# A change to a kernel

A Trainium2 kernel in raw Bass. Each change is traced through the code before it is run; then its result is given, and at the end why.

## The inputs

From the reference program:

~~~python
kernel_name = 'mk_decoder_postln_d2_seqx_r8_7a09f6'
~~~

The reference program's inputs, by name, type and shape:

~~~text
x: float32 [64, 64, 128]
ctx_1024: float32 [64, 64, 128]
mask_BxS2_bk0: bool [64, 64]
L0_attn_w_qkv: float32 [128, 384]
L0_attn_w_proj: float32 [128, 128]
L0_attn_b_proj: float32 [128]
L0_xattn_Wq: float32 [128, 128]
L0_xattn_Wk: float32 [128, 128]
L0_xattn_Wv: float32 [128, 128]
L0_xattn_Wo: float32 [128, 128]
L0_xattn_bo: float32 [128]
L0_ffn_fast_b: float32 [16, 16]
L0_ffn_w_fc: float32 [512, 128]
L0_ffn_w_proj: float32 [128, 512]
L0_ffn_u: float32 [512, 16]
L0_ffn_v: float32 [16, 128]
L0_ffn_gate: float32 []
L1_attn_Wq: float32 [128, 2048]
L1_attn_Wk: float32 [128, 2048]
L1_attn_Wv: float32 [128, 2048]
L1_attn_Wo: float32 [1024, 128]
L1_attn_lq1: float32 [64]
L1_attn_lk1: float32 [64]
L1_attn_lq2: float32 [64]
L1_attn_lk2: float32 [64]
L1_xattn_g1: float32 [128]
L1_xattn_b1: float32 [128]
L1_xattn_g2: float32 [128]
L1_xattn_b2: float32 [128]
L1_xattn_Wq: float32 [128, 1024]
L1_xattn_Wkv: float32 [128, 2048]
L1_xattn_Wout: float32 [1024, 128]
L1_ffn_router_w: float32 [128, 8]
L1_ffn_w1: float32 [8, 128, 512]
L1_ffn_b1: float32 [8, 512]
L1_ffn_w2: float32 [8, 512, 128]
L1_ffn_b2: float32 [8, 128]
~~~

## The kernel

This version passes the check below. Parts that the changes do not touch are left out, as marked.

~~~python
from contextlib import ExitStack
import concourse.bass as bass
from concourse import mybir
F32 = mybir.dt.float32
BF16 = mybir.dt.bfloat16
I32 = mybir.dt.int32
U8 = mybir.dt.uint8
U32 = mybir.dt.uint32
ALU = mybir.AluOpType
ACT = mybir.ActivationFunctionType
AX = mybir.AxisListType
P = 128
B, S, D = 64, 64, 128
NPAIR = B * S // P
NI = 2 * NPAIR
H0, HD0 = 16, 8
# ... lines 17 to 23 left out
VW = 2 * HD0 + 2
LAMBDA = 0.8
def wait(eng, sem, count):
    if not isinstance(count, int) or count > 0:
        eng.wait_ge(sem, count)
# ... lines 29 to 33 left out
        self.psum = ctx.enter_context(nc.psum_tensor("bank", [P, 8, 512], F32))
        self.bank = [self.psum[:, n, :] for n in range(8)]
# ... lines 36 to 44 left out
    def sb(self, name, shape, dt=F32, ctx=None):
        side = "right" if ctx in self.right else "left"
        return (ctx or self.ctx).enter_context(self.nc.sbuf_tensor(name, shape, dt, side=side))
    def sem(self, name, ctx=None):
        ctx = ctx or self.ctx
        handle = self.nc.alloc_semaphore(name)
        if ctx not in self.sems:
            self.sems[ctx] = []
            ctx.callback(self.give_back, ctx)
        self.sems[ctx].append(handle)
        return handle
# ... lines 56 to 59 left out
    def __init__(self, core, ctx, tag, parts, later=()):
        self.loaded, self.all, self.parts = core.sem(f"{tag}_loaded"), 16 * len(parts), []
        self.later_loaded = core.sem(f"{tag}_later_loaded") if later else None
        self.tile = {}
        for n, (name, shape, source, view) in enumerate(parts + list(later)):
            if name not in self.tile:
                self.tile[name] = core.sb(f"{tag}_{name}", shape, F32, ctx)
            self.parts.append((view(self.tile[name]), source, self.loaded if n < len(parts) else self.later_loaded))
    def transfers(self):
        return self.parts
    def start(self, eng, first=0, end=None):
        for tile, source, loaded in self.transfers()[first:end]:
            eng.dma_start(tile, source).then_inc(loaded, 16)
def low_head_loads(core, ctx, tag, w_q, w_k, w_v, w_o, bias):
    parts = [("raw", [P, 4, P], w, lambda t, n=n: t[:, n, :]) for n, w in enumerate((w_q, w_k, w_v, w_o))]
    return EarlyLoads(core, ctx, tag, parts, [("bias_rows", [P, D], bcast_rows(bias), lambda t: t[:, :])])
class Constants:
    def __init__(self, core, ctx):
        self.core, self.nc = core, core.nc
        self.zeroed, self.ident_done = core.sem("const_zeroed", ctx), core.sem("const_ident_done", ctx)
        self.causal_done, self.bf16_done = core.sem("const_causal_done", ctx), core.sem("const_bf16_done", ctx)
    def vector(self, dve):
        core, nc = self.core, self.nc
        nc.vector.memset(core.ident[:, :], 0.0).then_inc(self.zeroed, 1)
        nc.vector.memset(core.causal[:, :], 0.0).then_inc(self.zeroed, 1)
        nc.vector.memset(core.eps_pow[:, :], -0.5).then_inc(self.zeroed, 1)
        nc.vector.memset(core.eps[:, :], EPS).then_inc(self.zeroed, 1)
    def vector_bf16(self, dve):
        dve.wait_ge(self.ident_done, 1)
        self.nc.vector.tensor_copy(self.core.identb[:, :], self.core.ident[:, :]).then_inc(self.bf16_done, 1)
    def gpsimd(self, pool):
        core, nc = self.core, self.nc
        pool.wait_ge(self.zeroed, 4)
        nc.gpsimd.affine_select(out=core.ident[:, :], in_=core.ident[:, :], compare_op=ALU.not_equal,
                                fill=1.0, base=0, pattern=[[-1, P]], channel_multiplier=1).then_inc(self.ident_done, 1)
        for b in range(2):
            half = core.causal[b * S:(b + 1) * S, :]
            pool.wait_ge(self.ident_done, 1)
            wait(pool, self.causal_done, b)
            nc.gpsimd.affine_select(out=half, in_=half, compare_op=ALU.is_ge, fill=NEG, base=0,
                                    pattern=[[-1, S]], channel_multiplier=1).then_inc(self.causal_done, 1)
class CausalHalves:
    def __init__(self, core, ctx, tag):
        L = S // 2
        self.left = core.sb(f"{tag}_mask_left", [P, 2, 2, 2, L], BF16, ctx)
        self.right = core.sb(f"{tag}_mask_right", [P, 2, L], BF16, ctx)
        self.is_last = core.sb(f"{tag}_mask_is_last", [P, 1], F32, ctx)
        self.bar_last = core.sb(f"{tag}_mask_bar_last", [P, 1], F32, ctx)
        self.not_last = core.sb(f"{tag}_mask_not_last", [P, 1], F32, ctx)
        self.filled = core.sem(f"{tag}_mask_filled", ctx)
    def fill(self, core, nc, dve):
        L = S // 2
        ends = core.ident[:, :].rearrange("p (q l) -> p q l", l=L)[:, :, L - 1]
        nc.vector.tensor_reduce(self.is_last[:, :], ends, AX.X, ALU.add).then_inc(self.filled, 1)
        nc.vector.memset(self.left[:, 0, :, 1, :], 0.0).then_inc(self.filled, 1)
        for q in range(4):
            at, s = slice(L * q, L * (q + 1)), L * (q % 2)
            same, tri = core.identb[at, None, at].to_broadcast([L, 2, L]), core.causal[at, s:s + L]
            nc.vector.tensor_copy(self.left[at, 0, :, 0, :], same).then_inc(self.filled, 1)
            nc.vector.tensor_copy(self.left[at, 1, :, 1, :], same).then_inc(self.filled, 1)
            nc.vector.tensor_copy(self.right[at, 0, :], tri).then_inc(self.filled, 1)
        dve.wait_ge(self.filled, 14)
        nc.vector.tensor_copy(self.left[:, 1, :, 0, :], self.is_last[:, :, None].to_broadcast([P, 2, L])).then_inc(self.filled, 1)
        nc.vector.tensor_scalar(self.not_last[:, :], self.is_last[:, :], -1.0, 1.0, ALU.mult, ALU.add).then_inc(self.filled, 1)
        nc.vector.tensor_scalar(self.bar_last[:, :], self.is_last[:, :], NEG, None, ALU.mult).then_inc(self.filled, 1)
        dve.wait_ge(self.filled, 17)
        nc.vector.tensor_scalar(self.left[:, 1, :, 1, :], self.left[:, 1, :, 1, :], self.not_last[:, :], None, ALU.mult)\
            .then_inc(self.filled, 1)
        nc.vector.tensor_scalar(self.right[:, 1, :], self.right[:, 0, :], self.bar_last[:, :], None, ALU.min)\
            .then_inc(self.filled, 1)
        dve.wait_ge(self.filled, 19)
class LowHeads:
    def __init__(self, core, ctx, consts, x_in, kv_in, x_mid, x_out, self_loads, cross_loads, later):
        self.core, self.nc, self.consts = core, core.nc, consts
        self.x_in, self.kv_in, self.x_mid, self.x_out = x_in, kv_in, x_mid, x_out
        self.loads, self.later = (self_loads, cross_loads), later
        def sb(name, shape, dt=F32):
            return core.sb(f"low_{name}", shape, dt, ctx)
# ... lines 138 to 144 stand in the diff
        self.x_t = sb("x_t", [P, 2, 2, P])
        self.x_res = sb("x_res", [P, 2, P])
        self.xT = sb("xT", [P, 2, 2, P])
        self.qT = sb("qT", [P, 2, P])
        self.kT = sb("kT", [P, 2, P])
        self.v_blk = sb("v_blk", [P, 2, 2, H0 // 2, VW])
        self.k_diag = sb("k_diag", [P, 2, 4, P])
        self.prob = sb("prob", [P, 2, H0, S])
        self.probT = sb("probT", [P, 8, P])
        self.row_max = sb("row_max", [P, 2, H0])
        self.inv_sum = sb("inv_sum", [P, 2, H0])
        self.o_norm = sb("o_norm", [P, 2, P])
        self.oT = sb("oT", [P, P])
        self.z = sb("z", [P, 2, P])
        self.stats = sb("stats", [P, 2, 6])
        self.mean_var = sb("mean_var", [P, 2, 2])
        self.rstd = sb("rstd", [P, 2, 1])
        self.y = sb("y", [P, 2, P])
# ... lines 163 to 170 stand in the diff
        self.kd_ready = sem("kd_ready")
        self.s_done, self.max_done, self.sub_done, self.exp_done = (sem("s_done"), sem("max_done"), sem("sub_done"),
                                                                    sem("exp_done"))
        self.inv_done, self.ones_done = sem("inv_done"), sem("ones_done")
        self.t_done, self.pT_ready, self.av_done, self.onorm_done = (sem("t_done"), sem("pT_ready"), sem("av_done"),
                                                                     sem("onorm_done"))
        self.ot_done, self.oT_ready, self.out_done = sem("ot_done"), sem("oT_ready"), sem("out_done")
        self.z_done, self.stats_done, self.mv_done, self.rstd_done, self.y_done = (
            sem("z_done"), sem("stats_done"), sem("mv_done"), sem("rstd_done"), sem("y_done"))
        self.veps_done, self.zb_done, self.yc_done = sem("veps_done"), sem("zb_done"), sem("yc_done")
    def slots(self, eng, slot, between=None):
        def written(i):
            slot(i, i // 2, i % 2, lambda d: 0 <= i + d < NI, lambda d: i + d >= NPAIR)
            if between:
                between(i)
        for i in range(-2, 8):
            written(i)
        with eng.Fori(2, NPAIR // 4 - 1) as q:
            for m in range(4):
                slot(4 * q + m, 2 * q + m // 2, m % 2, lambda d: True, lambda d: False)
        for i in range(NPAIR - 4, NPAIR + 4):
            written(i)
        with eng.Fori(NPAIR // 4 + 1, NI // 4 - 1) as q:
            for m in range(4):
                slot(4 * q + m, 2 * q + m // 2, m % 2, lambda d: True, lambda d: True)
        for i in range(NI - 4, NI + 3):
            written(i)
    def sync(self, sp, between=None):
        x_t, x_res, y = self.x_t, self.x_res, self.y
        x_loaded, res_loaded, stored = self.x_loaded, self.res_loaded, self.stored
        def rows(t, j):
            return t[bass.ds(j, 1), :, :].rearrange("o p d -> p (o d)")
        def load_x(j, k, par, cross):
            wait(sp, self.xt_done, j - 1)
            if cross:
                wait(sp, stored[par], 16 * (k + 1) - 8 * NPAIR)
            pair = j - NPAIR if cross else j
            sp.dma_start(x_t[:, par, 0, :], rows(self.x_mid if cross else self.x_in, pair)).then_inc(x_loaded[par], 16)
            if cross:
                sp.dma_start(x_t[:, par, 1, :], rows(self.kv_in, pair)).then_inc(x_loaded[par], 16)
        def slot(i, k, par, on, cr):
            if on(3):
                load_x(i + 3, k + par + 1, 1 - par, cr(3))
            if on(0):
                wait(sp, self.zb_done, i - 1)
                sp.dma_start(x_res[:, par, :], rows(self.x_mid, i - NPAIR) if cr(0) else rows(self.x_in, i))\
                    .then_inc(res_loaded[par], 16)
            if isinstance(i, int) and (1 <= i < 8 or NPAIR - 4 <= i < NPAIR + 4):
                for tile, source, loaded in self.later[i - 1 if i < 8 else i - NPAIR + 11::15]:
                    sp.dma_start(tile, source).then_inc(loaded, 16)
            if on(-3):
                wait(sp, self.y_done, i - 2)
                sp.dma_start(rows(self.x_out, i - 3 - NPAIR) if cr(-3) else rows(self.x_mid, i - 3), y[:, 1 - par, :])\
                    .then_inc(stored[1 - par], 16)
        self.loads[0].start(sp, 0, 3)
        load_x(0, 0, 0, False)
        self.loads[0].start(sp, 3, 5)
        self.slots(sp, slot, between)
    def tensor(self, pe, between=None):
        core, nc = self.core, self.nc
        ps_qk, ps_tail = core.bank[0], core.bank[1]
        ps_t = [core.bank[2], core.bank[3]]
        ps_v, ps_x = ps_t[0], ps_t[1][:, 0:2 * P]
        ps_s = [core.bank[4 + g] for g in range(4)]
        L = S // 2
        ps_o = ps_tail[:, 0:VW * H0 // 2].rearrange("p (g e) -> p g e", e=VW)
        ps_oT, ps_out = ps_tail[:, 2 * P:3 * P], ps_qk[:, 2 * P:3 * P]
        def cross_weights():
            pe.wait_ge(self.loads[1].loaded, self.loads[1].all)
            for n in range(4):
                last = nc.tensor.transpose(ps_tail[:, n * P:(n + 1) * P], self.loads[1].tile["raw"][:, n, :],
                                           core.ident[:, :])
            last.then_inc(self.flat_done, 1)
        def scores(i, par, cross):
            wait(pe, self.qT_ready, i + 1)
            wait(pe, self.kd_ready, i + 1)
            wait(pe, self.sub_done, 2 * i)
            for g in range(4):
                at = slice(32 * g, 32 * (g + 1))
                for b in range(2):
                    last = nc.tensor.matmul(
                        ps_s[g][b * S:(b + 1) * S, 0:4 * S].rearrange("p (h t) -> p h t", h=4),
                        self.qT[at, par, b * S:(b + 1) * S], self.k_diag[at, par, :, b * S:(b + 1) * S],
                        start=True, stop=not cross)
                if not cross and g % 2:
                    last.then_inc(self.s_done, 1)
            if cross:
                for half in range(2):
                    for g in range(4):
                        at = slice(32 * g, 32 * (g + 1))
                        cols = slice(half * S // 2, (half + 1) * S // 2)
                        last = nc.tensor.matmul(
                            ps_s[g][:, 0:4 * S].rearrange("p (h t) -> p h t", h=4)[:, :, cols],
                            self.masks.left[at, half, :, :, :].rearrange("p b f l -> p (b f l)"),
                            self.masks.right[at, half, None, :].to_broadcast([S // 2, 4, S // 2]), start=False,
                            stop=half == 1)
                        if half and g % 2:
                            last.then_inc(self.s_done, 1)
        def turn(i, par, c):
            wait(pe, self.exp_done, 2 * i - 1 + c)
            for hp in range(4):
                src = self.prob[:, 1 - par, 8 * c + 2 * hp:8 * c + 2 * hp + 2, :].rearrange("p h t -> p (h t)")
                last = nc.tensor.transpose(ps_t[c][:, hp * P:(hp + 1) * P], src, core.ident[:, :])
            last.then_inc(self.t_done, 1)
        def slot(i, k, par, on, cr):
            if on(0):
                wait(pe, self.pT_ready, 2 * i - 3)
# ... lines 278 to 294 stand in the diff
                        last = nc.tensor.matmul(ps_o[at, hp, :], self.probT[:, hp, at], self.v_blk[:, par, n // 2, hp, :],
                                                start=True, stop=True)
                last.then_inc(self.av_done, 1)
            if on(0):
                scores(i, par, cr(0))
# ... lines 300 to 307 stand in the diff
            if on(1):
# ... lines 309 to 316 stand in the diff
                nc.tensor.matmul(ps_qk[:, P:2 * P], self.wk[:, w, :], kv, start=True, stop=True).then_inc(self.k_done, 1)
            if on(-2):
# ... lines 319 to 325 stand in the diff
            if on(1):
                wait(pe, self.kT_ready, i + 2)
                nc.tensor.matmul(ps_qk[:, 0:P], self.wq[:, w, :], self.xT[:, 1 - par, 0, :], start=True, stop=True)\
                    .then_inc(self.q_done, 1)
            if on(-2):
                wait(pe, self.oT_ready, i - 1)
                nc.tensor.matmul(ps_out, self.oT[:, :], self.wo[:, int(cr(-2)), :], start=True, stop=True)\
                    .then_inc(self.out_done, 1)
            if isinstance(i, int) and i == -1:
                cross_weights()
        pe.wait_ge(self.consts.ident_done, 1)
        self.slots(pe, slot, between)
    def scalar(self, act, between=None):
        core, nc = self.core, self.nc
        ps_qk, ps_t = core.bank[0], [core.bank[2], core.bank[3]]
        ps_v, ps_x, ps_oT = ps_t[0], ps_t[1][:, 0:2 * P], core.bank[1][:, 2 * P:3 * P]
        def exps(i, par, c):
            wait(act, self.sub_done, 2 * i + 1 + c)
            half = self.prob[:, par, 8 * c:8 * c + 8, :].rearrange("p h t -> p (h t)")
            nc.scalar.activation(half, half, ACT.Exp).then_inc(self.exp_done, 1)
        def slot(i, k, par, on, cr):
            if on(2):
                wait(act, self.xt_done, i + 3)
                wait(act, self.v_done, i + 1)
                n = 2 if cr(2) else 1
                nc.scalar.activation(self.xT[:, par, 0:n, :].rearrange("p m t -> p (m t)"), ps_x[:, 0:n * P], ACT.Copy)\
                    .then_inc(self.xT_ready, 1)
            if on(1):
                wait(act, self.k_done, i + 2)
                wait(act, self.s_done, 2 * i)
                nc.scalar.activation(self.kT[:, 1 - par, :], ps_qk[:, P:2 * P], ACT.Copy).then_inc(self.kT_ready, 1)
            if on(-2):
                wait(act, self.ot_done, i - 1)
                wait(act, self.out_done, i - 2)
                nc.scalar.activation(self.oT[:, :], ps_oT, ACT.Copy).then_inc(self.oT_ready, 1)
            if on(-1):
                wait(act, self.av_done, i - 1)
                for c in range(2):
                    wait(act, self.t_done, 2 * i - 1 + c)
                    nc.scalar.activation(self.probT[:, 4 * c:4 * c + 4, :].rearrange("p h e -> p (h e)"), ps_t[c][:, :],
                                         ACT.Copy).then_inc(self.pT_ready, 1)
            if on(1):
                wait(act, self.q_done, i + 2)
                if on(-2):
                    wait(act, self.out_done, i - 1)
                nc.scalar.activation(self.qT[:, 1 - par, :], ps_qk[:, 0:P], ACT.Copy, scale=float(HD0) ** -0.5)\
                    .then_inc(self.qT_ready, 1)
            if on(0):
                exps(i, par, 0)
            if on(1):
                wait(act, self.v_done, i + 2)
# ... lines 377 to 385 stand in the diff
        self.slots(act, slot, between)
    def vector(self, dve, between=None):
        core, nc = self.core, self.nc
        ps_tail = core.bank[1]
        ps_o = ps_tail[:, 0:VW * H0 // 2].rearrange("p (g e) -> p g e", e=VW)
        ps_out = core.bank[0][:, 2 * P:3 * P]
# ... lines 392 to 401 stand in the diff
                    self.row_max[:, par, 8 * c:8 * c + 8].rearrange("p (g h) -> p g h", g=2))
        def highest(i, par, c):
            half, top = views(par, c)
            wait(dve, self.s_done, 2 * i + 1 + c)
            nc.vector.tensor_reduce(top, half, AX.X, ALU.max).then_inc(self.max_done, 1)
        def shift(i, par, c):
            half, top = views(par, c)
            if c == 0:
                wait(dve, self.t_done, 2 * i - 2)
            wait(dve, self.max_done, 2 * i + 1 + c)
            nc.vector.tensor_tensor(self.prob[:, par, 8 * c:8 * c + 8, :].rearrange("p (g h) t -> p g h t", g=2), half,
                                    top[:, :, :, None].to_broadcast([P, 2, 4, S]), ALU.subtract).then_inc(self.sub_done, 1)
        def slot(i, k, par, on, cr):
            if on(-3):
                wait(dve, self.stats_done, i - 2)
            if on(-2):
                wait(dve, self.av_done, i - 1)
                nc.vector.reciprocal(self.inv_sum[:, par, :].rearrange("p (g o) -> p g o", o=2), ps_o[:, :, 2 * HD0:VW])\
                    .then_inc(self.inv_done, 1)
            if on(-3):
                nc.vector.bn_aggr(self.mean_var[:, 1 - par, :], self.stats[:, 1 - par, :]).then_inc(self.mv_done, 1)
            if on(-2):
                wait(dve, self.ot_done, i - 3)
                wait(dve, self.inv_done, i - 1)
                nc.vector.tensor_tensor(
                    self.o_norm[:, par, :].rearrange("p (g o e) -> p g o e", g=H0 // 2, o=2),
                    ps_o[:, :, 0:2 * HD0].rearrange("p g (o e) -> p g o e", o=2),
                    self.inv_sum[:, par, :].rearrange("p (g o) -> p g o", o=2)[:, :, :, None]
                    .to_broadcast([P, H0 // 2, 2, HD0]), ALU.mult).then_inc(self.onorm_done, 1)
            if on(0):
                highest(i, par, 0)
                highest(i, par, 1)
                shift(i, par, 0)
                shift(i, par, 1)
            if on(-2):
                wait(dve, self.zb_done, i - 1)
                wait(dve, self.out_done, i - 1)
                if on(1):
                    wait(dve, self.qT_ready, i + 2)
                nc.vector.tensor_tensor(self.z[:, par, :], self.z[:, par, :], ps_out, ALU.add).then_inc(self.z_done, 1)
            if on(-2):
                wait(dve, self.z_done, i - 1)
# ... lines 444 to 452 stand in the diff
        self.consts.vector_bf16(dve)
        dve.wait_ge(self.head_done, 3)
        nc.vector.tensor_reduce(self.head_of[:, :], self.all_heads[:, :].rearrange("p (g j) -> p j g", j=4), AX.X, ALU.add)\
            .then_inc(self.head_done, 1)
        dve.wait_ge(self.loads[0].loaded, self.loads[0].all)
        take_weights(0, [self.loads[0].tile["raw"][:, n, :] for n in range(4)], 0)
        dve.wait_ge(self.consts.causal_done, 2)
        dve.wait_ge(self.consts.bf16_done, 1)
        self.masks.fill(core, nc, dve)
        dve.wait_ge(self.flat_done, 1)
        take_weights(1, [ps_tail[:, n * P:(n + 1) * P] for n in range(4)], 5)
        self.slots(dve, slot, between)
    def gpsimd(self, pool, between=None):
        core, nc = self.core, self.nc
        def slot(i, k, par, on, cr):
            if on(-2):
                if isinstance(i, int) and i == 2:
                    for loads in self.loads:
                        pool.wait_ge(loads.later_loaded, 16)
                wait(pool, self.res_loaded[par], 16 * k)
                wait(pool, self.y_done, i - 3)
                nc.gpsimd.tensor_tensor(self.z[:, par, :], self.x_res[:, par, :], self.bias_rows[int(cr(-2))][:, :], ALU.add)\
                    .then_inc(self.zb_done, 1)
            if on(1):
                wait(pool, self.s_done, 2 * i)
                wait(pool, self.kT_ready, i + 2)
                nc.gpsimd.tensor_tensor(self.k_diag[:, 1 - par, :, :],
                                        self.kT[:, 1 - par, None, :].to_broadcast([P, 4, P]),
                                        self.head_of[:, :, None].to_broadcast([P, 4, P]), ALU.mult)\
                    .then_inc(self.kd_ready, 1)
            if on(-3):
                wait(pool, self.mv_done, i - 2)
                nc.gpsimd.tensor_tensor(self.rstd[:, 1 - par, :], self.mean_var[:, 1 - par, 1:2], core.eps[:, :], ALU.add)\
                    .then_inc(self.veps_done, 1)
                wait(pool, self.veps_done, i - 2)
                nc.gpsimd.tensor_tensor(self.rstd[:, 1 - par, :], self.rstd[:, 1 - par, :], core.eps_pow[:, :], ALU.pow)\
                    .then_inc(self.rstd_done, 1)
            if on(-3):
                wait(pool, self.stored[1 - par], 16 * (k - 2 + par))
                wait(pool, self.rstd_done, i - 2)
                nc.gpsimd.tensor_tensor(self.y[:, 1 - par, :], self.z[:, 1 - par, :],
                                        self.mean_var[:, 1 - par, 0:1].to_broadcast([P, P]), ALU.subtract)\
                    .then_inc(self.yc_done, 1)
                wait(pool, self.yc_done, i - 2)
                nc.gpsimd.tensor_tensor(self.y[:, 1 - par, :], self.y[:, 1 - par, :],
                                        self.rstd[:, 1 - par, :].to_broadcast([P, P]), ALU.mult).then_inc(self.y_done, 1)
        self.consts.gpsimd(pool)
        pool.wait_ge(self.head_done, 1)
        pool.wait_ge(self.consts.causal_done, 2)
        nc.gpsimd.affine_select(out=self.all_heads[:, :], in_=self.all_heads[:, :], compare_op=ALU.is_ge, fill=0.0,
                                base=0, pattern=[[-HD0, H0]], channel_multiplier=1).then_inc(self.head_done, 1)
        pool.wait_ge(self.head_done, 2)
        nc.gpsimd.affine_select(out=self.all_heads[:, :], in_=self.all_heads[:, :], compare_op=ALU.is_ge, fill=0.0,
                                base=HD0 - 1, pattern=[[HD0, H0]], channel_multiplier=-1).then_inc(self.head_done, 1)
        pool.wait_ge(self.head_done, 4)
        self.slots(pool, slot, between)
def feed_forward_loads(core, ctx, w_fc, w_proj, u, v, fast_b, gate):
    NT, R = FF // P, u.shape[1]
    whole = lambda t: t[:, :]
    return (EarlyLoads(core, ctx, "ffn_w", [
        ("w", [P, 2 * NT, P], w_fc.rearrange("(t p) d -> p t d", p=P), lambda t: t[:, 0:NT, :]),
        ("w", [P, 2 * NT, P], w_proj, lambda t: t[:, NT:2 * NT, :].rearrange("p t d -> p (t d)"))]),
            EarlyLoads(core, ctx, "ffn_lr", [
                ("u", [P, NT, R], u.rearrange("(t p) r -> p t r", p=P), lambda t: t[:, :, :]),
                ("v", [R, D], v, whole), ("fb", [R, R], fast_b, whole), ("gate", [P, 1], bcast_rows(gate), whole)]))
class FeedForwardWeights:
    def __init__(self, core, ctx, kept, loads):
        self.core, self.nc = core, core.nc
        self.ternary, self.low_rank = loads
        NT = FF // P
        R = self.low_rank.tile["fb"].shape[1]
        def sb(name, shape):
            return core.sb(f"ffnw_{name}", shape, F32, ctx)
        def sem(name):
            return core.sem(f"ffnw_{name}", ctx)
        self.w_hidden, self.w_out = sb("w_hidden", [P, FF]), core.sb("ffnw_w_out", [P, NT, P], F32, kept)
        self.sc, self.thr, self.nthr = sb("sc", [P, 2 * NT]), sb("thr", [P, 2 * NT]), sb("nthr", [P, 2 * NT])
# ... lines 530 to 538 left out
    def vector(self, dve, i, low):
# ... lines 540 to 560 left out
        if i == NI + 2:
# ... lines 562 to 568 left out
    def gpsimd(self, pool, i):
        nc, NT = self.nc, FF // P
        def step(at, half):
            cols = slice(half * NT, (half + 1) * NT)
# ... lines 573 to 586 left out
    def tensor(self, pe, i, low):
        core, nc, R = self.core, self.nc, self.R
# ... lines 589 to 594 left out
        if i == NI:
            pe.wait_ge(low.sub_done, 2 * NI)
# ... lines 597 to 603 left out
        if i == NI + 1:
# ... lines 605 to 608 left out
        if i == NI + 2:
            pe.wait_ge(self.copied, 4)
            nc.tensor.matmul(self.bank_lr[:, :], self.m_sb[:, :], self.uT[:, :], start=True, stop=True).then_inc(self.lr_done, 1)
    def scalar(self, act, i, low):
        nc, R = self.nc, self.R
        NT = FF // P
        if i == NI:
            act.wait_ge(self.ut_done, 1)
            nc.scalar.activation(self.uT[:, :], self.bank_uT[0:R, :], ACT.Copy).then_inc(self.copied, 1)
            nc.scalar.activation(self.fbT[:, :], self.bank_m[0:R, 0:R], ACT.Copy).then_inc(self.copied, 1)
            act.wait_ge(self.wt_done, 1)
            nc.scalar.activation(self.above[:, 0:NT, :].rearrange("p t d -> p (t d)"), self.bank_w[0][:, :], ACT.Copy)\
                .then_inc(self.copied, 1)
        if i == NI + 1:
            act.wait_ge(self.m_done, 1)
            nc.scalar.activation(self.m_sb[:, :], self.bank_m[0:R, 0:D], ACT.Copy).then_inc(self.copied, 1)
            act.wait_ge(self.wt_done, 2)
            nc.scalar.activation(self.w_out[:, :, :].rearrange("p t d -> p (t d)"), self.bank_w[1][:, :], ACT.Copy)\
                .then_inc(self.copied, 1)
class FeedForward:
    GP = 2
    NG = NPAIR // 2
    def __init__(self, core, kept, x_in, x_out, weights, low):
        self.core, self.nc, self.x_in, self.x_out, self.weights, self.low = core, core.nc, x_in, x_out, weights, low
        GP, NT = self.GP, FF // P
        def sb(name, shape, dt=F32):
            return core.sb(f"ffn_{name}", shape, dt, kept)
        def sem(name):
            return core.sem(f"ffn_{name}")
# ... lines 638 to 650 left out
        self.xt_done, self.xT_ready, self.h_done, self.relu_done, self.sq_done, self.out_done = (
            sem("xt_done"), sem("xT_ready"), sem("h_done"), sem("relu_done"), sem("sq_done"), sem("out_done"))
# ... lines 653 to 673 left out
        for par in range(2):
# ... lines 675 to 677 left out
    def sync_first(self, sp, i):
        if i in (NI - 3, NI - 2):
            self.load(sp, i - NI + 3, i - NI + 3)
# ... lines 681 to 693 left out
    def tensor(self, pe, between=None):
        core, nc, GP, NT = self.core, self.nc, self.GP, FF // P
        x, xT, r2, ps_x, ps_h, ps_out = self.x, self.xT, self.r2, self.ps_x, self.ps_h, self.ps_out
        w_hidden, w_out = self.weights.w_hidden, self.weights.w_out
        def slot(g, k, m, on):
            if on(1):
                wait(pe, self.x_loaded[(m + 1) % 4], 16 * (k + 1 + (m + 1) // 4))
                wait(pe, self.xT_ready, g + 1)
# ... lines 702 to 704 left out
            if on(0):
                wait(pe, self.xT_ready, g + 1)
                if isinstance(g, int) and g == 0:
                    pe.wait_ge(self.weights.ready, 1)
                    pe.wait_ge(self.low.pT_ready, 2 * NI)
# ... lines 710 to 721 left out
        pe.wait_ge(self.low.z_done, NI)
        self.slots(pe, slot, between)
        self.drain(pe, slot)
    def scalar(self, act, between=None, drain=False):
        nc, GP, NT = self.nc, self.GP, FF // P
        def slot(g, k, m, on):
            if on(1):
                wait(act, self.xt_done, g + 2)
                wait(act, self.h_done, NT * g)
                nc.scalar.activation(self.xT[:, (m + 1) % 2, :], self.ps_x[:, 0:GP * P], ACT.Copy).then_inc(self.xT_ready, 1)
# ... lines 732 to 781 left out
        core, nc = self.core, self.nc
# ... lines 783 to 857 left out
class DiffWeights:
    def __init__(self, core, ctx, early, inputs, lam):
        self.core, self.nc, self.early, self.inputs, self.lam = core, core.nc, early, inputs, lam
        def sb(name, shape):
            return core.sb(f"diffw_{name}", shape, F32, ctx)
        def sem(name):
            return core.sem(f"diffw_{name}", ctx)
# ... lines 865 to 879 left out
    def tensor(self, pe, g, low, ffn_weights):
        nc, flat, raw = self.nc, self.flat, self.early.raw
        for m in self.transposed.get(g, ()):
            n, q = m % 2, m // 2
            if m == 0:
                pe.wait_ge(low.z_done, NI)
# ... lines 886 to 892 left out
        if g in self.multiplied:
# ... lines 894 to 896 left out
            for t in range(4):
                for par in range(2):
                    rows = slice(par * HD1, (par + 1) * HD1)
# ... lines 900 to 903 left out
    def scalar_low(self, act, i):
        if i == NI - 3:
            act.wait_ge(self.lam_dot_done, 1)
            self.nc.scalar.activation(self.lam_exp[:, :], self.lam_dot[:, :], ACT.Exp).then_inc(self.lam_exp_done, 1)
    def scalar(self, act, g):
        for m in self.transposed.get(g, ()):
            n, q = m % 2, m // 2
            act.wait_ge(self.t_done, m + 1)
            self.nc.scalar.activation(self.flat[:, n, 4 * q:4 * q + 4, :].rearrange("p t d -> p (t d)"),
                                      self.banks[m % 2][:, :], ACT.Copy).then_inc(self.t_copied, 1)
        if g in self.multiplied and self.multiplied[g] == self.NQ - 1:
            act.wait_ge(self.prod_done, 2 * self.NQ)
            dst, src = self.product(self.NQ - 1, 1)
            self.nc.scalar.activation(dst, src, ACT.Copy, scale=float(HD1) ** -0.5).then_inc(self.prod_copied, 1)
# ... lines 918 to 920 left out
    def vector_low(self, dve, i):
        nc, lam_done, scale = self.nc, self.lam_done, self.vo_scale
        if i == NI - 4:
# ... lines 924 to 928 left out
        if i == NI - 2:
# ... lines 930 to 949 left out
class LatentInputs:
# ... lines 951 to 953 left out
        self.core, self.nc, self.a, self.early, self.cat, self.mask, self.route, self.xe = (
            core, core.nc, a, early, cat, mask, route, xe)
        def sb(name, shape, dt=F32):
            return core.sb(f"lat_{name}", shape, dt, ctx)
        def sem(name):
            return core.sem(f"lat_{name}")
# ... lines 960 to 977 left out
        def sb(name, shape, dt=F32):
            return self.core.sb(f"latw_{name}", shape, dt, ctx)
# ... lines 980 to 983 left out
        core = self.core
# ... lines 985 to 1005 left out
    def vector(self, dve, i):
# ... lines 1007 to 1018 left out
        if 1 <= i <= 3:
            part = slice(((0, 24, 44, B))[i - 1], (0, 24, 44, B)[i])
# ... lines 1021 to 1043 left out
    def copies(self, act, units):
        for m in units:
            n, q = m // 2, m % 2
            act.wait_ge(self.t_done, m + 1)
            self.nc.scalar.activation(self.flat[:, n, 4 * q:4 * q + 4, :].rearrange("p t d -> p (t d)"),
                                      self.t_banks[m % 2][:, :], ACT.Copy).then_inc(self.t_copied, 1)
    def products(self, pe):
# ... lines 1051 to 1053 left out
        for u, (kind, q) in enumerate(self.prods):
            if u == 3:
                pe.wait_ge(self.score_copied, 2)
            for t in range(4):
                for par in range(2):
                    rows, hp = slice(par * HD1, (par + 1) * HD1), 4 * q + t
                    left, right = ((flat[rows, 2, hp, :], wo[rows, hp, :]) if kind == "vo"
                                   else (flat[rows, 0, hp, :], flat[rows, 1, hp, :]))
# ... lines 1062 to 1067 left out
    def take_scores(self, act):
        for u in range(2):
            for par in range(2):
                act.wait_ge(self.prod_done, 2 * u + par + 1)
                dst = self.w_score[:, :, :].rearrange("p (t o) d -> p t o d", o=2)[:, 4 * u:4 * u + 4, par, :]
                self.nc.scalar.activation(dst, self.p_banks[u][par][:, :].rearrange("p (t d) -> p t d", t=4), ACT.Copy,
                                          scale=float(HD1) ** -0.5).then_inc(self.score_copied, 1)
    def take_first_values(self, act):
        act.wait_ge(self.prod_done, 5)
        self.nc.scalar.activation(self.w_vo[:, 0, 0:4, :], self.p_banks[2][0][:, :].rearrange("p (t d) -> p t d", t=4), ACT.Copy)\
            .then_inc(self.vo_copied, 1)
        act.wait_ge(self.b1_done, 1)
        self.nc.scalar.activation(self.route.b1T[:, :], self.core.bank[0][:, 0:self.NB1], ACT.Copy).then_inc(self.b1_copied, 1)
    def take_values(self, dve):
        for u, par in ((2, 1), (3, 0), (3, 1)):
# ... lines 1083 to 1085 left out
def differential_attention_phase(core, ctx, x_in, x_out, cat_out, ctx_in, early, inputs, ffn, latent):
# ... lines 1087 to 1089 left out
    L = S // 2
    LO, WIDE = HS * L, 3 * HS * L
    with ExitStack() as own:
        def sb(name, shape, dt=F32):
            return core.sb(f"diff_{name}", shape, dt, ctx)
        def sem(name):
            return core.sem(f"diff_{name}", own)
        w_score, wv2 = inputs.w_score, inputs.wv2
        wv = [early.raw[:, 2, 0:H1 // 2, :], wv2[:, :, :]]
# ... lines 1099 to 1120 left out
        xt_done, xT_ready = sem("xt_done"), sem("xT_ready")
# ... lines 1122 to 1134 left out
        strips = [slice(32 * n, 32 * (n + 1)) for n in range(4)]
# ... lines 1136 to 1146 left out
        def have(i, back=0):
            return not isinstance(i, int) or 0 <= i - back < NPAIR
        def more(i):
            return not isinstance(i, int) or i + 1 < NPAIR
# ... lines 1151 to 1191 left out
        def _(pe):
# ... lines 1193 to 1206 left out
            def mixes(n, d):
# ... lines 1208 to 1211 left out
                for q in range(4):
                    at = slice(L * q, L * (q + 1))
                    for half in (slice(0, D // 2), slice(D // 2, D)):
                        nc.tensor.matmul(ps_mix[q][half, :], x_rep[at, 0, half], probT[at, d, 0:2 * LO], start=True,
                                         stop=False)
                for q in range(4):
                    at = slice(L * q, L * (q + 1))
                    for half in (slice(0, D // 2), slice(D // 2, D)):
# ... lines 1220 to 1222 left out
            def values(n, d):
                pe.wait_ge(mix_act, 2 * (n + 1))
                pe.wait_ge(mix_dve, 2 * (n + 1))
                for t in range(4):
                    for att in range(2):
                        for at in strips:
                            par = at.start // HD1
                            tokens = mix[:, att:4 - att:3 - 2 * att, 2 * t + par, :, :].rearrange("p f b l -> p b f l")
                            last = nc.tensor.matmul(
                                ps_mix[0][at, t * P:(t + 1) * P].rearrange("p (b f l) -> p b f l", b=2, f=2),
                                wv[att][:, 4 * d + t, at], tokens, start=(att == 0), stop=(att == 1))
# ... lines 1234 to 1256 left out
            def pair(i):
                for d in range(2):
                    n = 2 * i + d
                    if have(i):
                        if d == 0:
                            pe.wait_ge(xT_ready, i + 1)
# ... lines 1263 to 1270 left out
                    if isinstance(i, int) and i == NPAIR:
# ... lines 1272 to 1279 left out
                    if isinstance(i, int) and i == NPAIR and d == 0:
# ... lines 1281 to 1297 left out
            pe.wait_ge(ffn.xT_ready, ffn.NG)
# ... lines 1299 to 1304 left out
        def _(act):
            def copy_xT(i):
                act.wait_ge(xt_done, i + 1)
                wait(act, s_done, 4 * i)
                nc.scalar.activation(xT[:, :], ring[0][:, 0:P], ACT.Copy).then_inc(xT_ready, 1)
            def copy_keys(n, d, k):
# ... lines 1311 to 1313 left out
                nc.scalar.activation(keys[:, k // 2, 4 * (k % 2):4 * (k % 2) + 4, :].rearrange("p h t -> p (h t)"),
                                     ring[(k + d) % 2][:, :], ACT.Copy).then_inc(k_copied, 1)
# ... lines 1316 to 1319 left out
            def pair(i):
                for d in range(2):
# ... lines 1322 to 1331 left out
                    if have(i, 1):
                        act.wait_ge(mix_done, n - 1)
                        wait(act, o_done, n - 2)
                        for q in range(2):
                            nc.scalar.activation(mix[:, q % 2::2, :, q // 2, :],
                                                 ps_mix[q][:, :].rearrange("p (f h l) -> p f h l", f=2, h=HS), ACT.Copy)\
                                .then_inc(mix_act, 1)
                    if isinstance(i, int) and i == NPAIR:
# ... lines 1340 to 1343 left out
                    if have(i, 1):
# ... lines 1345 to 1347 left out
                        nc.scalar.activation(oT[:, d, :, :].rearrange("p t e -> p (t e)"), ps_mix[0][:, :], ACT.Copy)\
                            .then_inc(o_copied, 1)
                    if isinstance(i, int) and i == NPAIR and d == 0:
# ... lines 1351 to 1358 left out
        def _(dve):
# ... lines 1360 to 1459 left out
            for q in range(4):
                at, s = slice(L * q, L * (q + 1)), L * (q % 2)
# ... lines 1462 to 1504 left out
def latent_attention_and_experts(core, x_in, out_rows, cat, a, latent, route, xe):
# ... lines 1506 to 1508 left out
    L = S // 2
    with ExitStack() as ctx:
        def sb(name, shape, dt=F32):
            return core.sb(f"lat_{name}", shape, dt, ctx)
        def sem(name):
            return core.sem(f"lat_{name}")
# ... lines 1515 to 1555 left out
        def live(i):
            return not isinstance(i, int) or 0 <= i < NPAIR
# ... lines 1558 to 1565 left out
        def routing_bank(i):
            return ps_g if isinstance(i, int) and i == NPAIR + 2 else ps_x
# ... lines 1568 to 1572 left out
        def _(sp):
# ... lines 1574 to 1580 left out
            def pair(i, par):
# ... lines 1582 to 1593 left out
                if isinstance(i, int) and i == NPAIR + 1:
# ... lines 1595 to 1607 left out
        def _(pe):
            def transpose_cat(i):
# ... lines 1610 to 1614 left out
                if isinstance(i, int) and i == 0:
# ... lines 1616 to 1622 left out
            def contexts(i, par, b):
                for tq in range(4):
                    for r in range(4):
                        at = slice(L * r, L * (r + 1))
# ... lines 1627 to 1631 left out
            def outputs(i, first, end):
                for n in range(first, end):
                    odd, m = n // 8, n % 8
                    last = nc.tensor.matmul(ps_o, ctxT[:, 2 * m + odd, :, :].rearrange("p b s -> p (b s)"),
                                            w_vo[:, odd, m, :], start=(n == 0), stop=(n == 15))
                if end == 16:
                    last.then_inc(o_done, 1)
            def scores(n, i, c, par):
# ... lines 1640 to 1642 left out
                for m in range(4):
                    b, hp = m // 2, m % 2
                    last = nc.tensor.matmul(ps[:, m * T:(m + 1) * T],
                                     query[:, c % 2, b, 2 * hp:2 * hp + 2, :].rearrange("p h s -> p (h s)"),
                                     catT[:, par, b, :], start=True, stop=True)
                last.then_inc(s_done, 1)
            def pair(i, par):
                for c in range(4):
                    n = 4 * i + c
                    if live(i):
# ... lines 1653 to 1655 left out
                        if isinstance(i, int) and i == 0:
# ... lines 1657 to 1679 left out
                    if live(i):
                        if isinstance(i, int) and n == 0:
# ... lines 1682 to 1700 left out
        def _(act):
            def copy_catT(i, par):
                act.wait_ge(ct_done, i + 1)
                wait(act, s_done, 4 * (i - 1))
                nc.scalar.activation(catT[:, par, :, :].rearrange("p b t -> p (b t)"), ps_x[:, 0:2 * T], ACT.Copy)\
# ... lines 1706 to 1713 left out
            def pair(i, par):
                for c in range(4):
                    n = 4 * i + c
                    if live(i):
                        act.wait_ge(g_done, n + 1)
                        wait(act, s_done, n - 1)
                        nc.scalar.activation(query[:, c % 2, :, :, :],
                                             ps_g[:, :].rearrange("p (h b s) -> p b h s", h=4, b=2), ACT.Copy)\
# ... lines 1722 to 1726 left out
                    if c == 3 and live(i - 1):
                        act.wait_ge(c_done, i)
                        wait(act, o_done, i - 1)
                        for r in range(2):
                            nc.scalar.activation(evicted(r), ps_c[r][:, :].rearrange("p (b g s) -> p b g s", b=2, g=8),
                                                 ACT.Copy).then_inc(even_copied, 1)
                    if c == 0 and live(i - 3):
                        act.wait_ge(yt_done, i - 2)
                        wait(act, logits_done, i - 3)
                        nc.scalar.activation(yT[:, :], routing_bank(i)[:, 256:256 + P], ACT.Copy).then_inc(yT_ready, 1)
# ... lines 1737 to 1740 left out
        def _(dve):
# ... lines 1742 to 1795 left out
            def last(i, ahead):
                return isinstance(i, int) and i == NPAIR + ahead
# ... lines 1798 to 1862 left out
        def _(pool):
            def scatter(i, par):
                final = isinstance(i, int) and i == NPAIR + 2
# ... lines 1866 to 1869 left out
                if isinstance(i, int):
# ... lines 1871 to 1879 left out
            def pair(i, par):
                for c in range(4):
# ... lines 1882 to 1891 left out
                    final = isinstance(i, int) and i == NPAIR + 2
# ... lines 1893 to 1919 left out
class Experts:
    NT, NR = FF // P, CAP // P
    def __init__(self, core, ctx, out_rows, xe, a, route, rows_scattered, norms_stored):
        self.core, self.nc, self.out_rows, self.xe, self.a, self.route = core, core.nc, out_rows, xe, a, route
        self.rows_scattered, self.norms_stored = rows_scattered, norms_stored
        NT, NR = self.NT, self.NR
        def sb(name, shape, dt=F32):
            return core.sb(f"exp_{name}", shape, dt, ctx)
        def sem(name):
            return core.sem(f"exp_{name}")
# ... lines 1930 to 1995 left out
    def scalar(self, act):
        nc, route, NT, NR = self.nc, self.route, self.NT, self.NR
        def take_rows(e):
            act.wait_ge(self.rt_done, e + 1)
            wait(act, self.h_done, NT * (e - 1))
            nc.scalar.activation(self.rT[:, e % 2, :], self.ps_x[:, :], ACT.Copy).then_inc(self.rT_ready, 1)
# ... lines 2002 to 2093 left out
        core = Core(nc, ctx)
# ... lines 2095 to 2142 left out
~~~

## The check

Each version is built for the chip and then run in the instruction-level simulator with its race detector on. The run must end, and the outputs must be finite and agree with the reference within bounds. A version can fail by a data race, a semaphore race, a deadlock, NaN or inf, wrong values, a read of memory that it has not written, or a refusal by the build. The simulator fills memory that was never written with NaN and refuses most reads of bytes that still belong to an earlier tile. The race detector takes semaphore waits and drains, with what follows from them, as order. Queue order serves between TensorE's matmuls and transposes, except in the row-tile case below; on another engine it does not order a compute instruction's write after an earlier compute instruction's read, whatever the distance. It also counts as data races, when nothing orders them, two engines on one PSUM bank and 32-partition quadrant, reads included; two matmuls from different row tiles of one tiling mode into one bank and quadrant; and two Pool instructions in which different Q7 cores both read or both write the same 16 partitions, the cores being counted from each operand's start partition. A wait on an engine's compute instruction covers its earlier compute instructions. Most reads of SBUF or PSUM bytes last written under another tensor's name are refused, padding included.

## Change 1, to the kernel above

~~~diff
--- before.py
+++ after.py
@@ -138,7 +138,7 @@
         def sem(name):
             return core.sem(f"low_{name}", ctx)
         self.wq, self.wk, self.wo = sb("wq", [P, 2, P]), sb("wk", [P, 2, P]), sb("wo", [P, 2, P])
-        self.wv = sb("wv", [P, 2, 2, P])
+        self.wv = sb("wv", [P, 2, 2, S])
         self.all_heads, self.head_of = sb("all_heads", [P, H0]), sb("head_of", [P, 4])
         self.bias_rows = [loads.tile["bias_rows"] for loads in self.loads]
         self.masks = CausalHalves(core, ctx, "low")
@@ -163,8 +163,7 @@
         self.x_loaded = [sem(f"x_loaded{p}") for p in range(2)]
         self.res_loaded = [sem(f"res_loaded{p}") for p in range(2)]
         self.stored = [sem(f"stored{p}") for p in range(2)]
-        self.wv_zeroed, self.flat_done, self.w_copied, self.head_done = (sem("wv_zeroed"), sem("flat_done"),
-                                                                         sem("w_copied"), sem("head_done"))
+        self.flat_done, self.w_copied, self.head_done = sem("flat_done"), sem("w_copied"), sem("head_done")
         self.xt_done, self.xT_ready = sem("xt_done"), sem("xT_ready")
         self.k_done, self.q_done, self.v_done = sem("k_done"), sem("q_done"), sem("v_done")
         self.qT_ready, self.kT_ready, self.v_ready = sem("qT_ready"), sem("kT_ready"), sem("v_ready")
@@ -278,17 +277,15 @@
                 for b in range(2):
                     for n in range(4):
                         odd, at = n // 2, b * S + L * (n % 2)
-                        last = nc.tensor.matmul(ps_v[L * n:L * (n + 1), b * P:(b + 1) * P],
+                        last = nc.tensor.matmul(ps_v[L * n:L * (n + 1), b * S:(b + 1) * S],
                                                 self.xT[:, par, int(cr(0)), at:at + L], self.wv[:, int(cr(0)), odd, :],
                                                 start=True, stop=True)
                 last.then_inc(self.v_done, 1)
             if on(-2):
-                wait(pe, self.onorm_done, i - 2)
-                wait(pe, self.oT_ready, i - 2)
                 if isinstance(i, int) and i == 2:
                     pe.wait_ge(self.w_copied, 10)
                 for hp in range(8):
-                    if hp % 4 == 0:
+                    if hp == 4 or hp == 0 and not on(0):
                         wait(pe, self.pT_ready, 2 * i - 3 + hp // 4)
                     for n in range(4):
                         at = slice(L * n, L * (n + 1))
@@ -300,8 +297,8 @@
             if on(2):
                 cross = cr(2)
                 wait(pe, self.x_loaded[par], 32 * (k + 2) - 8 * NPAIR if cross else 16 * (k + 2))
-                wait(pe, self.xT_ready, i + 2)
-                wait(pe, self.pT_ready, 2 * i - 2)
+                if isinstance(i, int) and i < 2:
+                    wait(pe, self.xT_ready, i + 2)
                 for m in range(2 if cross else 1):
                     last = nc.tensor.transpose(ps_x[:, m * P:(m + 1) * P], self.x_t[:, par, m, :], core.ident[:, :])
                 last.then_inc(self.xt_done, 1)
@@ -309,8 +306,8 @@
                 w = int(cr(1))
                 if isinstance(i, int) and i == -1:
                     pe.wait_ge(self.w_copied, 5)
-                wait(pe, self.xT_ready, i + 2)
-                wait(pe, self.qT_ready, i + 1)
+                if isinstance(i, int) and i < 2:
+                    wait(pe, self.xT_ready, i + 2)
                 if on(-3):
                     wait(pe, self.z_done, i - 2)
                 kv = self.xT[:, 1 - par, w, :]
@@ -319,7 +316,7 @@
                 wait(pe, self.onorm_done, i - 1)
                 nc.tensor.transpose(ps_oT, self.o_norm[:, par, :], core.ident[:, :]).then_inc(self.ot_done, 1)
             if on(-1):
-                wait(pe, self.v_ready, i + 1 if on(0) else NI)
+                wait(pe, self.v_ready, 2 * i + 2 if on(0) else 2 * NI)
                 turn(i, par, 0)
                 wait(pe, self.xT_ready, i + 3 if on(2) else NI)
                 turn(i, par, 1)
@@ -377,9 +374,11 @@
                 wait(act, self.av_done, i)
                 if isinstance(i, int) and i == -1:
                     act.wait_ge(self.ones_done, 3)
-                nc.scalar.activation(self.v_blk[:, 1 - par, :, :, 0:2 * HD0],
-                                     ps_v[:, 0:2 * P].rearrange("p (b g e) -> p b g e", b=2, e=2 * HD0),
-                                     ACT.Copy).then_inc(self.v_ready, 1)
+                for odd in range(2):
+                    at = slice(odd * S, (odd + 1) * S)
+                    nc.scalar.activation(self.v_blk[at, 1 - par, :, :, odd * HD0:(odd + 1) * HD0],
+                                         ps_v[at, 0:P].rearrange("p (b g e) -> p b g e", b=2, e=HD0),
+                                         ACT.Copy).then_inc(self.v_ready, 1)
             if on(0):
                 exps(i, par, 1)
         self.loads[1].start(act)
@@ -392,10 +391,9 @@
         def take_weights(w, src, count):
             for dst, n in ((self.wq, 0), (self.wk, 1), (self.wo, 3)):
                 nc.vector.tensor_copy(dst[:, w, :], src[n]).then_inc(self.w_copied, 1)
-            dve.wait_ge(self.wv_zeroed, 1)
             for odd in range(2):
                 nc.vector.tensor_copy(
-                    self.wv[:, w, odd, :].rearrange("p (g o e) -> p g o e", o=2, e=HD0)[:, :, odd, :],
+                    self.wv[:, w, odd, :].rearrange("p (g e) -> p g e", e=HD0),
                     src[2].rearrange("p (g o e) -> p g o e", o=2, e=HD0)[:, :, odd, :]).then_inc(self.w_copied, 1)
         def views(par, c):
             return (core.psum[:, 4 + 2 * c:6 + 2 * c, 0:4 * S].rearrange("p g (h t) -> p g h t", h=4),
@@ -444,9 +442,8 @@
                 nc.vector.bn_stats(self.stats[:, par, :], self.z[:, par, :]).then_inc(self.stats_done, 1)
         self.consts.vector(dve)
         nc.vector.memset(self.all_heads[:, :], 1.0).then_inc(self.head_done, 1)
-        nc.vector.memset(self.wv[:, :, :, :], 0.0).then_inc(self.wv_zeroed, 1)
         both = self.v_blk[:, :, :, :, :].rearrange("p n b g e -> p (n b g) e")
-        nc.vector.memset(both[:, :, 2 * HD0:VW], 0.0).then_inc(self.ones_done, 1)
+        nc.vector.memset(both, 0.0).then_inc(self.ones_done, 1)
         dve.wait_ge(self.ones_done, 1)
         for odd in range(2):
             nc.vector.memset(both[odd * S:(odd + 1) * S, :, 2 * HD0 + odd], 1.0).then_inc(self.ones_done, 1)
~~~

### Trace

1. Hunks in order.
 - `wv` shrinks from [P,2,2,128] to [P,2,2,64].
 - Semaphore `wv_zeroed` goes.
 - PE v matmuls write `ps_v` (bank 2) columns `b*S:(b+1)*S`. The waits on `onorm_done` and `oT_ready` before the AV matmuls (bank 1) go, and the hp 0 wait on `pT_ready` stays only when `on(0)` is false.
 - The x transposes (bank 3) keep `xT_ready` only for i < 2 and lose `pT_ready`.
 - The k matmul (bank 0) keeps `xT_ready` only for i < 2 and loses `qT_ready`.
 - The turn waits on `v_ready` at 2i+2 or 2*NI.
 - ACT copies v in two half-partition instructions, one increment each.
 - `take_weights` packs `wv` and drops its wait.
 - The `wv` memset goes, and the `v_blk` memset covers the whole tile.

2. Shape of `wv`. Destination `wv[:, w, odd, :]` as (g e), e=8, is [P,8,8]. Source 128 columns as (g o e) at `odd` is [P,8,8]. With w and odd in {0,1}, all 256 elements per partition are written, so no zero fill is needed. `w_copied` still rises 3+2=5 per call, matching the waits at 5 and 10. The tile falls from 2048 to 1024 bytes, so space is no concern.

3. What else did the wait on `wv_zeroed` order on DVE? Before it came the constant memsets and `all_heads`. `dve.wait_ge(self.ones_done, 1)` still follows them, and `head_done` 3 precedes the read of `all_heads`. The write after write on `wv` vanished with the memset. No printed line names `wv_zeroed` now; lines left out cannot be checked.

4. v matmul layout. n=0,1 have odd=0 and output partitions 0-31, 32-63; n=2,3 have odd=1 and partitions 64-127. The stationary operand is 128x32 and the moving one 128x64, in column tiles 0/32/64/96 with the full row extent, so there are no differing row tiles. b=0 fills columns 0-63 and b=1 columns 64-127. ACT reads `ps_v[at, 0:P]` as (b g e) = 2x8x8 on each half, exactly the written bytes. The destination `v_blk[at, 1-par, :, :, odd*8:(odd+1)*8]` is also [64,2,8,8], and starts at partition 0 or 64 match the source.

5. Who writes the rest of `v_blk`? Even heads sit on partitions 0-63 in columns 0-7, odd heads on 64-127 in columns 8-15. The opposite blocks must be zero, since AV contracts over all 128 partitions. `nc.vector.memset(both, 0.0)` zeroes 2x2x8x18 elements, then the wait on `ones_done` 1 precedes the two memsets of ones in columns 16 and 17. ACT waits `ones_done` 3 at i=-1, before its first copy, and nobody writes the zero blocks again. PE reaches them through `v_ready`, which follows that ACT wait. The values equal the former ones.

6. `v_ready` counting. ACT slot i copies item i+1, so items 0..i give 2i+2. PE slot i runs `turn(i, par, 0)`, overwriting bank 2, after v of item i. Slot 1 needs items 0 and 1: 4 = 2*1+2. Slot 20 needs 42. Slot 63 needs 128, and slot 64 uses 2*NI=128, the total. Neither half copy can be missed. AV in slot i reads item i-2, whose count 2i-2 lies below the 2i waited in slot i-1; for i=2 slot 1 waited for 4. All increments come from ACT.

7. Can slot 1's v matmuls meet ACT still reading item 0's v in bank 2? Slot 0 has no turn and `pT_ready` is -1. But slot 0 waits `kT_ready` for i+2 = 2 before q. The second kT copy is issued in ACT slot 0, behind both v copies of ACT slot -1, and a wait covers the engine's earlier compute instructions. For i ≥ 2, slot i-1's turn waited `v_ready` 2i.

8. ACT overwriting `v_blk[1-par]` with item i+1: the last reader is AV of item i-1, and `wait(act, self.av_done, i)` stands in front of both half copies. Both also follow `v_done` i+2. The halves do not overlap each other.

9. AV matmuls write `ps_o` in bank 1. Needed: DVE finished reading item i-3 (`onorm_done` i-2), ACT finished reading `ps_oT` of item i-3 (`oT_ready` i-2). In slot i-1 PE executed `wait(pe, self.onorm_done, i - 1)` and `wait(pe, self.oT_ready, i - 1)`, with values i-2. This holds from i=3; for i=2 both thresholds were 0 and `w_copied` 10 guards bank 1 against DVE reading the transposed weights. At i=65 slot 64 waited 63, as required.

10. `pT_ready` at hp 0. With `on(0)`, the slot starts with `wait(pe, self.pT_ready, 2 * i - 3)`, the same value. At i=64, 65 `not on(0)` keeps it: 125 and 127. hp 4 waits 2i-2 on every path, since `and` binds first. In the loop i=8 gives 13 at the start and 14 at hp 4.

11. x transposes write bank 3. ACT must have copied x of items up to i+1 (`xT_ready` i+2) and the second prob half of item i-2 (`pT_ready` 2i-2). The latter is waited at hp 4 earlier in this slot for i ≥ 2 and is not positive before. For the former, slot i-1's turn waited `(i-1)+3 = i+2`, since `on(2)` at i implies it at i-1. Slot 1 waits 4, what slot 2 needs; i=-2..1 keep the explicit wait. Across loop borders: slot 27 is the last trip of q=6 and waits 30, what slot 28 needs; slot 35 waits 38, what slot 36 needs.

12. k matmul. It reads `xT[:, 1-par]` of item i+1, needing `xT_ready` i+2. For i ≥ 2 that is the same wait in slot i-1: at i=62, `on(1)` holds, slot 61 has `on(2)` and waits 64. For i=-1..1 it is explicit. Bank 0 also needs ACT done with q of item i, `qT_ready` i+1. `scores(i, ...)` waits exactly that earlier in the slot for i ≥ 0; at i=-1 it is 0. kT of item i was waited in slot i-1 before q, and `z_done` i-2 for `ps_out` is kept.

13. Do instructions of `between` disturb these closures? Semaphores only rise, and every removed threshold was met earlier on the same PE queue with no later use of the same region by these readers. The bodies using the tail banks are left out, but their waits are not altered.

14. Could a cycle arise? Removed waits only loosen. The doubled `v_ready` threshold is met by the same ACT slots as before; ACT slot i needs `v_done` i+2 and `av_done` i, both issued in PE slot i+1 before its turn. That order is acyclic.

15. Weighing. The edits remove waits whose values are implied and pack v with complete writes. The riskiest access is the AV operand, whose zero blocks rest on `memset(both, 0.0)` and ACT's `ones_done` 3; the turn over bank 2 is closed by `v_ready` 2i+2. No fault was met, so the forecast is that the check is passed, the residual doubt lying in left-out lines that might name `v_ready` or `wv_zeroed`.

Verdict before the run: it passes the check (chance of passing: 95 in 100).

### Result

The version passed the check. It also gave the right result on a Trainium2 chip.

## Why change 1 passed

A near version failed with a data race:

~~~text
PsumBankConflict: PSUM bank conflict (core 0): PE WRITE(bank) and the earlier Activation READ(bank) both use PSUM bank 3, partitions 0-31, and nothing orders them: the earlier instruction is Activation instruction #6 and engine PE is only synchronized with Activation instructions through #0.
Prior Instruction I-3441 : ACT Activation wait:S[low_xt_done]>=1 out=[dt.float32@low_xT_set:[[512, 128], [1, 128]]] in=[dt.float32@bank_set+1536:[[4096, 128], [1, 128]], 0, 1, 0] func=ActivationFunctionType.Copy  update:S[low_xT_ready]++1
[cut]
~~~

From that version to this one:

~~~diff
--- before.py
+++ after.py
@@ -298,4 +298,6 @@
                 cross = cr(2)
                 wait(pe, self.x_loaded[par], 32 * (k + 2) - 8 * NPAIR if cross else 16 * (k + 2))
+                if isinstance(i, int) and i < 2:
+                    wait(pe, self.xT_ready, i + 2)
                 for m in range(2 if cross else 1):
                     last = nc.tensor.transpose(ps_x[:, m * P:(m + 1) * P], self.x_t[:, par, m, :], core.ident[:, :])
~~~

The easiest place to break is the x transpose into bank 3 in slot -1. Slot -2 transposes item 0 there, and ACT copies it out with `ps_x[:, 0:n * P]`. Slot -1 transposes item 1 into the same columns. The retained pair `if isinstance(i, int) and i < 2:` / `wait(pe, self.xT_ready, i + 2)` waits for 1, that first copy.

The near version lacks exactly this pair before the transposes. Its message names bank 3, an ACT Copy of 128 columns waiting on `low_xt_done` at 1 and raising `low_xT_ready`, and a PE write that nothing orders behind it. The reader is the item 0 copy; the writer, whose instruction the shown text does not print, is likely slot -1's transpose.

From i = 2 the wait is redundant. Slot i-1 ran `wait(pe, self.xT_ready, i + 3 if on(2) else NI)`, which gives i+2. That turn first runs in slot 1, so it cannot help slot -1. The k matmul's own wait comes after the transposes, too late.

The deciding rule is the check's: two engines on one bank and quadrant need an order. The Trainium skill's PSUM page likewise says such overlap is a hardware error, not arbitrated. This version passed in the simulator and, separately, on the chip.

The trace in hindsight. The forecast was right. Step 11 decided it: the bank 3 transposes need `xT_ready` i+2, the preceding turn supplies (i-1)+3, and the first slots "keep the explicit wait". It did not work slot -1 by hand, where the threshold is 1 and the near version failed. Step 15 called the AV operand with the zero blocks of `v_blk` the riskiest, mentioned the bank 2 turn, and did not name this place.

Recounted: 4 for slot 2, 30 for slot 28, 38 for slot 36, 64 for slot 62, and `v_ready` 128 at the end all hold.

Steps 3 and 13 leaned partly on left-out lines: other uses of `wv_zeroed` and the bodies of `between`. The pass settles both for this build.

To carry over. When a wait before a PSUM overwrite is dropped because the previous slot already waited for the same count, run the first slots by hand: where the conditional step holding that earlier wait has not yet run, the overwrite needs its own wait or another order.
